# A change to a kernel

A Trainium2 kernel in raw Bass. Each change is traced through the code before it is run; then its result is given, and at the end why.

## The inputs

From the reference program:

~~~python
kernel_name = 'mk_decoder_postln_d2_seqx_r4_7a6aaf'
~~~

The reference program's inputs, by name, type and shape:

~~~text
x: float32 [8, 256, 256]
ctx_1024: float32 [8, 256, 256]
itok_BxSx64_0_2047: int32 [8, 256, 64]
mask_SxS_bc0: bool [256, 256]
L0_attn_w_qkv: float32 [768, 256]
L0_attn_w_o: float32 [256, 256]
L0_xattn_Wq: float32 [256, 256]
L0_xattn_Wk: float32 [256, 256]
L0_xattn_Wv: float32 [256, 256]
L0_xattn_hist_W: float32 [256, 512]
L0_xattn_hist_b: float32 [512]
L0_xattn_hist_ln_g: float32 [512]
L0_xattn_hist_ln_b: float32 [512]
L0_xattn_ctx_W1: float32 [512, 128]
L0_xattn_ctx_b1: float32 [128]
L0_xattn_ctx_W2: float32 [128, 1]
L0_xattn_ctx_b2: float32 [1]
L0_xattn_kg_W1: float32 [512, 256]
L0_xattn_kg_b1: float32 [256]
L0_xattn_kg_ln_g: float32 [256]
L0_xattn_kg_ln_b: float32 [256]
L0_xattn_kg_W2: float32 [256, 144]
L0_xattn_kg_b2: float32 [144]
L0_xattn_proj_W: float32 [256, 256]
L0_xattn_proj_b: float32 [256]
L0_ffn_norm1_w: float32 [256]
L0_ffn_norm2_w: float32 [256]
L0_ffn_Wq: float32 [256, 256]
L0_ffn_Wdkv: float32 [128, 256]
L0_ffn_Wuk: float32 [256, 128]
L0_ffn_Wuv: float32 [256, 128]
L0_ffn_Wo: float32 [256, 256]
L0_ffn_ln_g: float32 [128]
L0_ffn_ln_b: float32 [128]
L0_ffn_gate_w: float32 [4, 256]
L0_ffn_gate_b: float32 [4]
L0_ffn_W1: float32 [4, 1024, 256]
L0_ffn_b1: float32 [4, 1024]
L0_ffn_W2: float32 [4, 256, 1024]
L0_ffn_b2: float32 [4, 256]
L1_attn_qkv_w: float32 [768, 256]
L1_attn_qkv_b: float32 [768]
L1_attn_w1w: float32 [64, 256]
L1_attn_w2w: float32 [64, 256]
L1_attn_r1w: float32 [64, 256]
L1_attn_r2w: float32 [64, 256]
L1_attn_memv_w: float32 [256, 256]
L1_attn_memv_b: float32 [256]
L1_attn_memg_w: float32 [16, 256]
L1_attn_memg_b: float32 [16]
L1_attn_mem_scale: float32 [16]
L1_attn_iter_mix: float32 []
L1_attn_out_w: float32 [256, 256]
L1_attn_out_b: float32 [256]
L1_attn_decay_logits: float32 [16]
L1_xattn_W_q: float32 [256, 256]
L1_xattn_W_kv_down: float32 [128, 256]
L1_xattn_W_kv_up: float32 [512, 128]
L1_xattn_W_out: float32 [256, 256]
L1_ffn_W_Q: float32 [256, 256]
L1_ffn_W_K: float32 [256, 256]
L1_ffn_W_O: float32 [256, 256]
L1_ffn_W_inv: float32 [256, 256]
L1_ffn_V_fwd: float32 [8, 256, 64]
L1_ffn_W_fwd: float32 [8, 256, 64]
L1_ffn_U_fwd: float32 [8, 256, 64]
L1_ffn_b_fwd: float32 [8, 256]
L1_ffn_V_inv: float32 [8, 256, 64]
L1_ffn_W_inv_exp: float32 [8, 256, 64]
L1_ffn_U_inv: float32 [8, 256, 64]
L1_ffn_b_inv: float32 [8, 256]
L1_ffn_router_w1: float32 [256, 256]
L1_ffn_router_b1: float32 [256]
L1_ffn_router_w2: float32 [8, 256]
L1_ffn_router_b2: float32 [8]
L1_ffn_alpha_bi: float32 []
L1_ffn_expert_bias: float32 [8]
~~~

## The kernel

This version passes the check below. Parts that the changes do not touch are left out, as marked.

~~~python
from contextlib import ExitStack
from dataclasses import dataclass
import numpy as np
import concourse.bass as bass
from concourse import mybir
F32 = mybir.dt.float32
BF16 = mybir.dt.bfloat16
I32 = mybir.dt.int32
ALU = mybir.AluOpType
ACT = mybir.ActivationFunctionType
AX = mybir.AxisListType
P = 128
B, T, D = 8, 256, 256
TT = T // P
# ... lines 15 to 18 left out
NE, HID = 4, 1024
# ... lines 20 to 28 left out
LAY0 = [("wv", 512), ("wo", 512), ("xqkv", KT * 768), ("xproj", 512), ("mq", 512), ("mqs", 512), ("muks", D), ("mdkv", KT * LAT), ("mukv", 512),
        ("mo", 512), ("gate", KT * NE), ("w1w", KT * 64), ("w2w", KT * 64),
# ... lines 31 to 51 left out
class Group:
    batches: tuple
    first_tile: int
    tiles: int
    room: int
def grouped(parts):
    groups, tile = [], 0
    for part in parts:
        n = len(part) * T
        tiles = (n + NE * (P - 1)) // P
        groups.append(Group(tuple(part), tile, tiles, n // P))
        tile += tiles
    return groups
class Steps:
    def __init__(self, eng, own, count=None):
        self.eng, self.own, self.count, self.open = eng, own, {} if count is None else count, {}
    def post(self, ins, sem=None):
# ... lines 69 to 72 left out
        self.open[sem.name] = (sem, n)
        return ins
    def settle(self):
        for sem, n in self.open.values():
            self.eng.wait_ge(sem, n)
        self.open = {}
# ... lines 79 to 137 left out
def decoder(nc, x, ctxT, itok, hist, lay0, lay1, const, negm, feat, gate_d, kern_d, x4_d, q_d, k_d, out):
    with ExitStack() as ctx:
# ... lines 140 to 142 left out
        def S(name):
            if name not in names:
                names[name] = stages[-1].enter_context(nc.semaphore(name))
            return names[name]
# ... lines 147 to 159 left out
        queued = [S("gathered")] + [S(f"scattered{g}") for g in range(3)]
# ... lines 161 to 211 left out
        KC = haloU[:].rearrange("p h s c -> p (h s c)").rearrange("p (k a t) -> p k a t", k=KT, a=3)
# ... lines 213 to 234 left out
        Zg, Yt, YL = [Zb[0], Zb[1], Yb[0]], [Yb[1], held[0]], held[1]
# ... lines 236 to 303 left out
        def tiles(src):
# ... lines 305 to 374 left out
        def weave(main, n_main, aside, n_aside):
            done = 0
            for i in range(n_main):
                next(main)
                while done * n_main < (i + 1) * n_aside:
                    next(aside)
                    done += 1
        def braid(main, n_main, asides):
            done = [0] * len(asides)
            for i in range(n_main):
                if main is not None:
                    next(main)
                for j, (steps, n) in enumerate(asides):
                    while done[j] * n_main < (i + 1) * n:
                        next(steps)
                        done[j] += 1
        def alone(steps, n):
            for _ in range(n):
                next(steps)
        ORDER = [8 * k + 2 * j + e for k in range(KT) for e in range(2) for j in range(4)]
        PAIRS = H // 2
        def score_banks(mode):
            return {"conv": [SM[0], SM[1]], "near": [SM[0], SM[1], SC], "causal": [SM[0], SM[1], SC],
                    "tally": [SM[0], SM[1]], "count": [SM[0], SM[1]]}[mode]
        def causal_like(mode):
            return mode in ("causal", "tally", "near")
        def flip_lag(mode):
            return 1 if mode in ("near", "causal", "tally") else 2
# ... lines 403 to 406 left out
        def attention_pe(pe, mode, inst, nth, hs, KFd, between=None):
# ... lines 408 to 430 left out
            def scores(i):
# ... lines 432 to 434 left out
                if mode == "near" and i in (0, PAIRS // 2):
                    pe.wait_ge(S("kc_ready"), nth * 15 + (6 if i == 0 else 15))
                taps = range(3) if mode == "near" else (1,)
                for t in range(TT):
                    cols = P if half and t == 0 else T
                    o = region(mode, t) * T
                    for a in taps:
                        for s, h in pair:
                            keys = KC[strip(h), h // 8, a, 0:cols] if mode == "near" else KFd[strip(h), h // 8, 0:cols]
                            pe.matmul(banks[s % NB][:, o:o + cols], query(h, t, a), keys,
# ... lines 445 to 586 left out
                    act.activation(hs.queries[:, e, k, 1:T + 1], src[:, k, 1:T + 1], ACT.Copy,
                                   scale=factors[:, e:e + 1]).then_inc(hs.asked, 1)
        def attention_dve(dve, st, mode, inst, nth, hs, counts=None, between=None):
            base = inst * H
            banks = score_banks(mode)
            NB = len(banks)
            def mask_scores(s):
                if s >= 2:
                    dve.wait_ge(S("scores_ready"), base + s - 1)
                dve.wait_ge(S("raw_ready"), s + 1)
                st.post(dve.tensor_tensor(AM[s % 2][:, :, 1:T + 1], two(SC), notmask[:], ALU.mult), S("masked"))
            def near_diagonals(s):
                dve.wait_ge(S("scores_ready"), base + s + 1)
                dve.wait_ge(S("diag_ready"), nth * H + s + 1)
                blk = banks[s % NB][:, P - 1:3 * P]
                st.post(dve.tensor_tensor(blk, blk, diagonal(s), ALU.add), S("diag_used"))
                st.settle()
            def row_max(s):
                dve.wait_ge(S("scores_ready"), base + s + 1)
                st.post(dve.tensor_reduce(negmax[:, ORDER[s], :], two(banks[s % NB]), AX.X, ALU.max, negate=True), S("max_ready"))
            def weight(s):
                h = ORDER[s]
                n = base + s
                dve.wait_ge(S("exp_done"), n + 1)
                for t in range(TT):
                    st.post(dve.scalar_tensor_tensor(PR[n % 4][:, t, :], PR[n % 4][:, t, :], 1.0, counts[:, t, :],
                                                     ALU.mult, ALU.mult, accum_out=rsum[:, t, h:h + 1]), S("weighted"))
            lag = 1 if mode == "conv" else 0
            for i in range(attention_slots(mode)):
                for s in (2 * i, 2 * i + 1):
                    if mode == "conv" and s < H:
                        mask_scores(s)
                    if mode == "near" and s < H:
                        near_diagonals(s)
                    if lag <= s < H + lag:
                        row_max(s - lag)
                if mode == "count" and 1 <= i <= PAIRS:
                    weight(2 * i - 2)
                    weight(2 * i - 1)
                if between is not None:
                    between(i)
                if i == attention_slots(mode) - 1:
                    dve.wait_ge(S("exp_done"), base + H)
                    st.settle()
                    st.post(dve.reciprocal(hs.rinv[:], rsum[:]), S("rinv_ready"))
                yield
        def scale_dve(dve, st, ring, inst):
            bank = ring.take(dve)
            ring.release(st, dve.tensor_copy(rT[:], bank[0:H, 0:T]))
            yield
            bank = ring.take(dve)
            dve.wait_ge(oa_free, inst + 1)
            ring.release(st, dve.tensor_tensor(YT[:], two(bank), YT[:], ALU.mult))
            yield
        def idle(n):
            for _ in range(n):
                yield
        def clear_block(queued=()):
            sems = [s for s in names.values() if s not in queued]
            with nc.Block() as block:
                @block.sync
                def _(sp):
                    for s in sems[0::5]:
                        sp.sem_clear(s)
                @block.scalar
                def _(act):
                    for s in sems[1::5]:
                        act.sem_clear(s)
                @block.vector
                def _(dve):
                    for s in sems[2::5]:
                        dve.sem_clear(s)
                @block.gpsimd
                def _(pool):
                    for s in queued:
                        pool.dma_reset(range(s.num, s.num + 1))
                        pool.sem_clear(s)
                    for s in sems[3::5]:
                        pool.sem_clear(s)
                @block.tensor
# ... lines 667 to 673 stand in the diff
        HX = [PRS[:, n * 512:(n + 1) * 512].rearrange("p (k t) -> p k t", k=KT) for n in range(B)]
        EH = [big[:, i * 512:(i + 1) * 512] for i in range(4)]
        EHT = [big[:, 2048 + i * 1024:3072 + i * 1024].rearrange("p (k t) -> p k t", k=4) for i in range(2)]
        EG = [arena[:, RES + n * 1024:RES + (n + 1) * 1024].rearrange("p (t f) -> p t f", t=TT) for n in range(B)]
        A1 = [Y[:, i, :] for i in range(2)]
        GROUPS = ((0, 5), (5, 8))
        AWR = [Z[0:g1 - g0, i, :] for i, (g0, g1) in enumerate(GROUPS)]
        AWS = [small[0:g1 - g0, 8 + 4 * i:12 + 4 * i] for i, (g0, g1) in enumerate(GROUPS)]
        AWC = [XT[:, 0, 128 * i:128 * i + TT * (g1 - g0) ** 2].rearrange("p (t n) -> p t n", t=TT) for i, (g0, g1) in enumerate(GROUPS)]
        CCR = [(X if i else ZT)[0:g1 - g0].rearrange("p k t -> p (k t)") for i, (g0, g1) in enumerate(GROUPS)]
        LG = [SC, SM[1]]
        W2P = small[:, 100:116]
        KP = X2[0:B, 0, :]
        KG = X2[0:B, 1, :]
        KPT = YT[:, 0, 0:2 * B].rearrange("p (k b) -> p k b", k=2)
        K2 = YT[0:B, 1, 0:144]
        K2v = K2.rearrange("b (h n) -> b h n", n=9)
        KH = YT[0:H, 0, 64:64 + 72].rearrange("h (b n) -> h b n", b=B)
        PICK = Xin[0:B].rearrange("b t d -> b (t d)")
        PICK2 = CT[0:B].rearrange("b t d -> b (t d)")
        def pick(b):
            src = PICK if b < 4 else PICK2
            return src[:, b % 4 * P:(b % 4 + 1) * P]
        open_stage()
        with nc.Block() as block:
            hx = Ring([PJ[0], PJ[1], SM[0]], [S(f"hx_full{i}") for i in range(3)], [S(f"hx_free{i}") for i in range(3)])
            ht = Ring(PT, [S(f"ht_full{i}") for i in range(2)], [S(f"ht_free{i}") for i in range(2)])
            a1 = Ring([OA], [S("a1_full")], [S("a1_free")])
            ring = Ring(PJ, pj_full, pj_free)
            @block.sync
            def _(sp):
                w = HIST_AT["ctx_W1"][0]
                sp.dma_start(arena[:, HIST0:HIST0 + w], hist[:, 0:w]).then_inc(S("hist_w_in"), 16)
                sp.dma_start(HX[0], ctxT[0]).then_inc(S("ctx_in0"), 16)
                sp.dma_start(arena[:, HIST0 + w:HIST0 + HIST_N], hist[:, w:HIST_N]).then_inc(S("hist_in"), 16)
                sp.dma_start(HX[1], ctxT[1]).then_inc(S("ctx_in1"), 16)
                sp.dma_start(const_sb[:], const).then_inc(S("const_in"), 16)
                for n in range(2, B):
                    sp.dma_start(HX[n], ctxT[n]).then_inc(S(f"ctx_in{n}"), 16)
                sp.dma_start(mask_in, negm).then_inc(S("mask_in"), 16)
                sp.dma_start(arena[:, 0:RES], lay0[:, 0:RES]).then_inc(S("lay0_in"), 16)
                sp.wait_ge(S("zeroed"), 1)
                for rows_d in rows_of:
                    n = rows_d.shape[0] // P
                    sp.dma_start(rows_d.rearrange("(r p) d -> p r d", p=P), zeros.unsqueeze(1).broadcast_to([P, n, D])).then_inc(S("rows_clear"), 16)
                sp.wait_ge(S("mask_in"), 16)
                sp.wait_ge(S("lay0_in"), 16)
                sp.wait_ge(S("rows_clear"), 16 * len(rows_of))
                sp.wait_ge(S("flag_ready"), 1)
            @block.tensor
            def _(pe):
                W = k3(hist_w("hist_W"), KT)
                def project(n, t):
                    if t == 0:
                        pe.wait_ge(S(f"ctx_in{n}"), 16)
                    bank = hx.claim(pe)
                    for k in range(KT):
                        ins = pe.matmul(bank[:], HX[n][:, k, t * P:(t + 1) * P], W[:, k, :], start=k == 0, stop=k == 1)
                    hx.fill(ins)
                def turn(n):
                    pe.wait_ge(S("gelu_done"), TT * (n + 1))
                    for c2 in range(2):
                        bank = ht.claim(pe)
                        for cc in range(2):
                            for t in range(TT):
                                f = (2 * c2 + cc) * P
                                ins = pe.transpose(bank[:, cc * T + t * P:cc * T + (t + 1) * P], EG[n][:, t, f:f + P], ident)
                        ht.fill(ins)
                def hidden(n):
                    ht.moved(pe)
                    bank = a1.claim(pe)
                    for k in range(4):
                        ins = pe.matmul(bank[:, 0:T], k3(hist_w("ctx_W1"), 4)[:, k, :], EHT[n % 2][:, k, :],
                                        start=k == 0, stop=k == 3)
                    a1.fill(ins)
                def logit(n):
                    i = 0 if n < GROUPS[0][1] else 1
                    g0, g1 = GROUPS[i]
                    pe.wait_ge(S("a1_free"), n + 1)
                    if n == 0:
# ... lines 754 to 757 left out
                for n in range(B + 3):
                    if 0 <= n - 2 < B:
# ... lines 760 to 762 left out
                        turn(n - 2)
# ... lines 764 to 959 left out
            def _(act):
# ... lines 961 to 990 left out
                for j, bank in enumerate((SM[0], SM[1], SC)):
# ... lines 992 to 1011 left out
        def turn(pe, bank, src):
# ... lines 1013 to 1023 left out
        def open_pe(pe, i, bp):
# ... lines 1025 to 1046 left out
            bp.fill(turn(pe, bp.claim(pe), Xs[i % 2]), "act")
# ... lines 1048 to 1084 left out
        def keys_pe(pe, mode, i, bp):
# ... lines 1086 to 1091 left out
            if mode == "near":
# ... lines 1093 to 1102 left out
        def keys_act(act, sa, mode, i, b, bp):
# ... lines 1104 to 1112 left out
            if mode == "near":
# ... lines 1114 to 1117 left out
        def keys_dve(dve, st, mode, i, b, bp):
# ... lines 1119 to 1138 left out
            if mode == "near":
                dve.wait_ge(NEAR.asked, 4 * i + 1)
                for j, (i0, i1) in enumerate(((0, 1), (0, 2), (1, 2))):
                    st.post(dve.tensor_tensor(NP[j], QF[:, :, i0:i0 + T], KF[:, :, i1:i1 + T], ALU.mult), S("products"))
            yield
            if mode == "near":
# ... lines 1145 to 1152 left out
            if mode == "near":
# ... lines 1154 to 1158 left out
            if mode == "near":
# ... lines 1160 to 1167 left out
            if mode == "near":
# ... lines 1169 to 1184 left out
        def near_pool(pool, ps, mode, i):
# ... lines 1186 to 1215 left out
            for slot in range(attention_slots(mode)):
                for s in (2 * slot, 2 * slot + 1):
                    if s < H:
                        diagonal_rows(s) if mode == "near" else band_rows(s)
# ... lines 1220 to 1243 left out
        def join_pe(pe, i, inst, bm):
# ... lines 1245 to 1251 left out
            bm.fill(turn(pe, bm.claim(pe), XM), "dve")
            yield
        def join_dve(dve, st, i, inst, bm):
# ... lines 1255 to 1258 left out
            yield from layernorm_rmsnorm(dve, st, norm_m, token_tiles(X2s[i % 2]), token_tiles(XM), tiles(bank), w0("norm1"), 2 * i + 1, i + 1)
# ... lines 1260 to 1273 left out
        def turn_pe(pe, i, bm):
            bm.fill(row_block(pe, bm.claim(pe), XTm, k3(w0("mdkv"), 2), 0, LAT), "dve")
            yield
            for w in ("mq", "mqs"):
                bm.fill(columns(pe, bm.claim(pe), k3(w0(w), 2), XTm), "dve")
                yield
            pe.wait_ge(S("lat_ready"), 2 * (i + 1))
            bank = bm.claim(pe)
            for t in range(TT):
                ins = pe.transpose(bank[:, t * P:(t + 1) * P], lat[:, t, :], ident)
            bm.fill(ins, "act")
            yield
            for w in (w0("mukv")[:, 0:D], w0("muks")):
                bank = bm.claim(pe)
                for m in range(2):
                    ins = pe.matmul(bank[:, m * T:(m + 1) * T], w[:, m * P:(m + 1) * P], LT, start=True, stop=True)
                bm.fill(ins, "dve")
                yield
            bank = bm.claim(pe)
            for t in range(TT):
                ins = pe.matmul(bank[:, t * D:(t + 1) * D], LT[:, t * P:(t + 1) * P], w0("mukv")[:, D:2 * D],
                                start=True, stop=True)
            bm.fill(ins, "act")
            yield
        def turn_act(act, sm, i, bm):
            yield from idle(3)
            bank = bm.take(act, "act")
            bm.release(sm, act.activation(LT, bank[:, 0:T], ACT.Copy), "act")
            act.wait_ge(S("q_rotated"), i + 1)
            mask_queries(act, QFc, FINE, parq)
            yield
            yield from idle(2)
            if i == 0:
                act.wait_ge(S("values_clear"), 1)
            move_v_act_b(act, sm, bm, VSc)
            yield
        def turn_dve(dve, st, i, bm):
            bank = bm.take(dve, "dve")
            bm.release(st, dve.tensor_copy(lat, two(bank, LAT)), "dve")
            st.settle()
            variance(dve, st, norm_m, token_tiles(lat))
            yield
            def times(w, to):
                bank = bm.take(dve, "dve")
                bm.release(st, dve.tensor_tensor(to, two(bank), w.unsqueeze(1).broadcast_to([P, KT, T]), ALU.mult), "dve")
                st.settle()
            def total(dst):
                return dve.tensor_tensor(dst[:, :, 1:T + 1], dst[:, :, 1:T + 1], Y[:], ALU.add)
            times(w0("cos"), QFc[:, :, 1:T + 1])
            normalized(dve, st, norm_m, token_tiles(lat), token_tiles(lat), 2 * i + 2)
            st.settle()
            for t in range(TT):
                st.post(dve.tensor_tensor(lat[:, t, :], lat[:, t, :], w0("ln_g"), ALU.mult))
            st.settle()
            yield
            times(w0("sin"), Y[:])
            st.post(total(QFc), S("q_rotated"))
            for t in range(TT):
                st.post(dve.tensor_tensor(lat[:, t, :], lat[:, t, :], w0("ln_b"), ALU.add), S("lat_ready"))
            st.settle()
            yield
            yield
            times(w0("cos"), KFc[:, :, 1:T + 1])
            yield
            times(w0("sin"), Y[:])
            st.post(total(KFc), S("k_rotated"))
            st.settle()
            yield
            yield
        def turn_pool(pool, i):
            yield
            root_pool(pool, norm_m, 2 * i + 2)
            yield from idle(TURN - 1)
        def judge_pe(pe, i, inst, bp):
            yield from scaled_out_pe(pe, inst, FINE, bp)
            bank = bp.claim(pe)
            bp.fill(summed(pe, bank, X2s[i % 2], YTc, k3(w0("mo"), 2)), "dve")
            yield
            yield
        def judge_dve(dve, st, q, g, i, inst, bp):
# ... lines 1354 to 1360 stand in the diff
            for t in range(TT):
                st.post(dve.tensor_tensor(Yt[i % 2][:, t, :], bank[:, t * D:(t + 1) * D], X2s[i % 2][:, t, :], ALU.add), S("y_ready"))
            st.settle()
            bp.release(st, dve.memset(small[:, 6:7], 0.0), "dve")
            yield
        def judge_pool(pool, i):
            yield from idle(3)
            root_pool(pool, norm_e, i + 1)
            yield
        def judge_sp(sp, i, b):
            yield from idle(3)
            sp.wait_ge(S("y_ready"), 2 * (i + 1))
            sp.dma_start(x4_d[b].rearrange("o p t d -> (o p) t d"), Yt[i % 2][:]).then_inc(S(f"y_out{i % 2}"), 16)
            yield
        def fine_pe(pe, i, inst):
            pe.wait_ge(S("k_rotated"), i + 1)
            yield from attention_pe(pe, "causal", inst, i, FINE, KFc[:, :, 1:T + 1])
        def move_v_act_b(act, sa, bank_of, dst):
            bank = bank_of.take(act, "act")
            for t in range(TT):
                ins = act.activation(vs_diag(dst, t), head_cols(bank[:, t * D:(t + 1) * D]), ACT.Copy)
                bank_of.release(sa, ins, "act") if t == TT - 1 else sa.post(ins)
        def gate_pe(pe, i, bg):
            pe.wait_ge(S("zn_ready"), 2 * (i + 1))
            bg.fill(turn(pe, bg.claim(pe), Zg[i % len(Zg)]), "act")
            yield
            bank = bg.claim(pe)
            for t in range(TT):
                for k in range(KT):
                    ins = pe.matmul(bank[:, t * NE:(t + 1) * NE], ZT[:, k, t * P:(t + 1) * P],
                                    k3(w0("gate"), 2)[:, k, :], start=k == 0, stop=k == 1)
            bg.fill(ins, "dve")
            yield
            pe.wait_ge(S("onehot_ready"), i + 1)
            bank = bg.claim(pe)
            pe.matmul(bank[:, 0:2 * NE], k3(c("causal"), TT)[:, 0, 0:P], flat(onehot), start=True, stop=False,
                      skip_group_check=True)
            pe.matmul(bank[:, NE:2 * NE], ones[:, 0:P], onehot[:, 0, :], start=False, stop=True, skip_group_check=True)
            pe.matmul(bank[:, 2 * NE:3 * NE], ones[:, 0:P], onehot[:, 0, :], start=True, stop=False, skip_group_check=True)
            bg.fill(pe.matmul(bank[:, 2 * NE:3 * NE], ones[:, 0:P], onehot[:, 1, :], start=False, stop=True,
                              skip_group_check=True), "dve")
            yield
        def gate_act(act, sm, i, bg):
            bank = bg.take(act, "act")
            bg.release(sm, act.activation(ZT[:], two(bank), ACT.Copy), "act")
            yield
            yield
            yield
        first = gate_s[:, 0:NE]
        base = gate_s[:, NE:2 * NE]
        lg = gate_s[:, 8:16].rearrange("p (t e) -> p t e", t=TT)
        top = gate_s[:, 16:18]
        place = gate_s[:, 18:20]
        spot = gate_s[:, 24:32].rearrange("p (t e) -> p t e", t=TT)
        def gate_dve(dve, st, q, i, bg):
            yield
            bank = bg.take(dve, "dve")
            bg.release(st, dve.tensor_tensor(lg, two(bank, NE), w0("gate_b").unsqueeze(1).broadcast_to([P, TT, NE]),
                                             ALU.add), "dve")
            if i == q.batches[0]:
                st.post(dve.tensor_scalar(first, c("iota")[:, 0:NE], float(q.room * P), None, ALU.mult))
                st.post(dve.tensor_scalar(base, c("iota")[:, 0:NE], float(q.room * P), None, ALU.mult))
            st.settle()
            st.post(dve.tensor_reduce(top, lg, AX.X, ALU.max))
            st.settle()
            st.post(dve.tensor_tensor(onehot, lg, top.unsqueeze(2).broadcast_to([P, TT, NE]), ALU.is_equal))
            st.settle()
            st.post(dve.tensor_scalar(left[:, :, 1], onehot[:, :, 0], -1.0, 1.0, ALU.mult, ALU.add))
            st.settle()
            for e in range(1, NE):
                st.post(dve.tensor_tensor(onehot[:, :, e], onehot[:, :, e], left[:, :, e], ALU.mult),
                        S("onehot_ready") if e == NE - 1 else None)
                st.settle()
                if e < NE - 1:
                    st.post(dve.tensor_tensor(left[:, :, e + 1], left[:, :, e], onehot[:, :, e], ALU.subtract))
                    st.settle()
            yield
            bank = bg.take(dve, "dve")
            st.post(dve.tensor_tensor(spot, two(bank, NE), base.unsqueeze(1).broadcast_to([P, TT, NE]), ALU.add))
            st.settle()
# ... lines 1441 to 1448 left out
        def gate_pool(pool, g, i):
# ... lines 1450 to 1452 left out
            for t in range(TT):
                pool.indirect_dma_start(rows_of[g][:, :], bass.IndirectOffsetOnAxis(ap=slots_i[:, i, t:t + 1], axis=0),
                                        Zg[i % len(Zg)][:, t, :], None).then_inc(S(f"scattered{g}"), 16)
            yield
        def route_dve(dve, st, g, q):
            one = slice(0, 1)
            J, K = q.tiles, q.room
# ... lines 1460 to 1493 left out
        def loaded(sp, g, q, a, j):
            return nc.values_load(ids_i[0:1, g, a, j:j + 1], engines=[mybir.EngineType.SP], min_val=0, max_val=3 if a == 0 else 3 * q.room + q.tiles - 1,
                                  skip_runtime_bounds_check_because="counts of comparisons, bounded by their number")
# ... lines 1497 to 1522 left out
        def route_sp(sp, g, q):
            sp.wait_ge(S("routed"), g + 1)
            sp.wait_ge(S(f"scattered{g}"), 16 * TT * len(q.batches))
# ... lines 1526 to 1529 left out
        def tile_sp(sp, g, q, j):
# ... lines 1531 to 1533 left out
            if j + 2 < q.tiles:
                load_up(sp, g, q, j + 2)
            yield
            if j + 2 < q.tiles:
# ... lines 1538 to 1587 left out
        def tile_dve(dve, st, g, q, j, bg):
# ... lines 1589 to 1595 left out
            elif g:
                last = GROUPED[g - 1]
# ... lines 1598 to 1601 left out
        def finish_pe(pe, i, bg):
# ... lines 1603 to 1605 left out
            bg.fill(turn(pe, bg.claim(pe), OUT), "act")
# ... lines 1607 to 1653 left out
        def finish_pool(pool, g, q, i):
            if i == q.batches[0]:
                for p in range(2):
                    pool.wait_ge(S(f"ys_out{g}_{(q.first_tile + p) % 2}"), 16 * ((q.tiles + 1 - p) // 2))
            if i:
                pool.wait_ge(S("added"), i)
            for t in range(TT):
                pool.indirect_dma_start(GY[:, t, :], None, rows_of[g][:, :],
                                        bass.IndirectOffsetOnAxis(ap=slots_i[:, i, t:t + 1], axis=0)).then_inc(S("gathered"), 16)
            yield
            root_pool(pool, norm_b, i + 1)
            yield
            yield
            yield
            yield
        def finish_sp(sp, q, i, out_of):
            def fetch(k):
                sp.wait_ge(S(f"y_out{k % 2}"), 16 * (k // 2 + 1))
                sp.dma_start(YL[:], x4_d[out_of(k)].rearrange("o p t d -> (o p) t d")).then_inc(S("y_back"), 16)
            b = out_of(i)
            if i == q.batches[0]:
                if i:
                    sp.wait_ge(S("out_ready"), 2 * i)
                fetch(i)
            yield
            yield
            sp.wait_ge(S("out_ready"), 2 * (i + 1))
            sp.dma_start(x4_d[b].rearrange("o p t d -> (o p) t d"), OUT[:]).then_inc(S("x_out"), 16)
            if i + 1 in q.batches:
                fetch(i + 1)
            yield
            yield
            sp.wait_ge(S("fs_ready"), i + 1)
            for m in range(4):
                sp.dma_start(feat[b, m].rearrange("o q t -> (o q) t"),
                             FS[64 * (m % 2):64 * (m % 2) + 64, m // 2, :]).then_inc(S("feat_out"), 16)
            sp.wait_ge(S("gs_ready"), i + 1)
            sp.dma_start(gate_d[b].rearrange("o h t -> (o h) t"), GS[:]).then_inc(S("feat_out"), 16)
            yield
        def layer0_programs(block, mode, x_of, out_of, b_of):
            groups = GROUPED if mode == "near" else ALONE
            batches = B if mode == "near" else 1
            spots = {}
            for name, bank in (("p", PT[1]), ("m", PJ[0]), ("g", PJ[1])):
                spots[name] = (bank, {to: S(f"{name}_full_{to}") for to in ("act", "dve")},
                               {to: S(f"{name}_free_{to}") for to in ("act", "dve")})
            def group_of(i):
                return next(g for g, q in enumerate(groups) if i in q.batches)
            def near_inst(i):
                return 2 * i - 1 if i else 0
            def fine_inst(i):
                return 2 * i + 2 if i < batches - 1 else 2 * batches - 1
            SIZE = {"open": OPEN, "keys": KEYS, "join": JOIN, "turn": TURN, "judge": JUDGE, "gate": GATE,
                    "route": ROUTE, "finish": FINISH}
            def slots(plan):
                return sum(TILE * len(range(*what[2:5])) if what[0] == "tiles" else SIZE.get(what[0], what[1]) for what in plan)
            def schedule(attend, do):
                def steps(plan):
                    for what in plan:
                        yield from do(*what)
                def beside(*plans):
                    return [(steps(plan), slots(plan)) for plan in plans if plan]
                if mode == "conv":
                    for plan in ((("open", 0), ("keys", 0)),):
                        alone(steps(plan), slots(plan))
                    alone(attend(mode, 0, 0), attention_slots(mode))
                    plan = (("join", 0), ("turn", 0))
                    alone(steps(plan), slots(plan))
                    alone(attend("causal", 0, 1), attention_slots("causal"))
                    plan = (("judge", 0), ("gate", 0), ("route", 0), ("tiles", 0, 0, groups[0].tiles), ("finish", 0))
                    alone(steps(plan), slots(plan))
                    return
                def near(i, *plans):
                    braid(attend("near", i, near_inst(i)), attention_slots("near"), beside(*plans))
                def fine(i, *plans):
                    braid(attend("causal", i, fine_inst(i)), attention_slots("causal"), beside(*plans))
                def chains(*plans):
                    braid(None, max(slots(plan) for plan in plans), beside(*plans))
                chains((("open", 0), ("keys", 0)))
                near(0, (("open", 1),))
                chains((("keys", 1),), (("join", 0),))
                near(1, (("turn", 0),), (("open", 2),))
                fine(0, (("keys", 2),), (("join", 1),))
                near(2, (("turn", 1),), (("judge", 0), ("open", 3)))
                fine(1, (("keys", 3),), (("join", 2),), (("gate", 0),))
# ... lines 1739 to 1758 stand in the diff
                def attend(kind, i, inst):
                    yield from idle(attention_slots(kind))
                def do(what, n, *span):
                    if what == "open":
                        yield from open_sp(sp, n, x_of(n + 1) if n + 1 < batches else None)
                    elif what == "judge":
                        yield from judge_sp(sp, n, out_of(n))
                    elif what == "route":
                        yield from route_sp(sp, n, groups[n])
                    elif what == "tiles":
                        for j in range(*span[0:3]):
                            yield from tile_sp(sp, n, groups[n], j)
                    elif what == "finish":
                        yield from finish_sp(sp, groups[group_of(n)], n, out_of)
                    else:
                        yield from idle(SIZE.get(what, n))
                schedule(attend, do)
                sp.wait_ge(S("x_in"), 16 * batches)
                sp.wait_ge(S("feat_out"), 80 * batches)
                sp.wait_ge(S("x_out"), 16 * batches)
            @block.tensor
            def _(pe):
                bp, bm, bg = (Bank(*spots[name]) for name in ("p", "m", "g"))
                banks = {"p": bp, "m": bm, "g": bg}
                def attend(kind, i, inst):
                    if kind == "causal":
                        yield from fine_pe(pe, i, inst)
                    else:
                        yield from attention_pe(pe, kind, inst, i, NEAR, KF[:, :, 1:T + 1])
                def do(what, n, *span):
                    if what == "open":
                        yield from open_pe(pe, n, bp)
                    elif what == "keys":
                        yield from keys_pe(pe, mode, n, bp)
                    elif what == "join":
                        yield from join_pe(pe, n, near_inst(n), bm)
                    elif what == "turn":
                        yield from turn_pe(pe, n, bm)
                    elif what == "judge":
                        yield from judge_pe(pe, n, fine_inst(n), bp)
                    elif what == "gate":
                        yield from gate_pe(pe, n, banks[span[0]] if span else bg)
                    elif what == "tiles":
                        for j in range(*span[0:3]):
                            yield from tile_pe(pe, groups[n], j, banks[span[3]] if len(span) == 4 else bg)
                    elif what == "finish":
                        yield from finish_pe(pe, n, banks[span[0]] if span else bg)
                    else:
                        yield from idle(SIZE.get(what, n))
                schedule(attend, do)
            @block.vector
            def _(dve):
                bp, bm, bg = (Bank(*spots[name]) for name in ("p", "m", "g"))
                posted = {}
                sta, stp, stm, stg = (Steps(dve, S(f"dve_{name}"), posted) for name in ("a", "p", "m", "g"))
                banks, steps = {"p": bp, "m": bm, "g": bg}, {"p": stp, "m": stm, "g": stg}
                def attend(kind, i, inst):
                    yield from attention_dve(dve, sta, kind, inst, i, FINE if kind == "causal" else NEAR)
                def do(what, n, *span):
                    if what == "open":
                        yield from open_dve(dve, stp, n, bp)
                    elif what == "keys":
                        yield from keys_dve(dve, stp, mode, n, b_of(n), bp)
                    elif what == "join":
                        yield from join_dve(dve, stm, n, near_inst(n), bm)
                    elif what == "turn":
                        yield from turn_dve(dve, stm, n, bm)
                    elif what == "judge":
                        yield from judge_dve(dve, stp, groups[group_of(n)], group_of(n), n, fine_inst(n), bp)
                    elif what == "gate":
                        yield from gate_dve(dve, steps[span[0]] if span else stg, groups[group_of(n)], n, banks[span[0]] if span else bg)
                    elif what == "route":
                        yield from route_dve(dve, stg, n, groups[n])
                    elif what == "tiles":
                        for j in range(*span[0:3]):
                            bank, st = (banks[span[3]], steps[span[3]]) if len(span) == 4 else (bg, stg)
                            yield from tile_dve(dve, st, n, groups[n], j, bank)
                    elif what == "finish":
                        yield from finish_dve(dve, steps[span[0]] if span else stg, n, banks[span[0]] if span else bg)
                    else:
# ... lines 1839 to 1841 left out
            def _(pool):
# ... lines 1843 to 1849 left out
                def do(what, n, *span):
                    if what == "open":
                        yield from open_pool(pool, n)
                    elif what == "keys":
                        yield from keys_pool(pool, ps, mode, n, b_of(n))
                    elif what == "join":
                        yield from join_pool(pool, n)
                    elif what == "turn":
                        yield from turn_pool(pool, n)
                    elif what == "judge":
                        yield from judge_pool(pool, n)
                    elif what == "gate":
                        yield from gate_pool(pool, group_of(n), n)
                    elif what == "finish":
                        yield from finish_pool(pool, group_of(n), groups[group_of(n)], n)
                    elif what == "tiles":
# ... lines 1866 to 1870 left out
            def _(act):
# ... lines 1872 to 1877 left out
                def do(what, n, *span):
                    if what == "open":
                        yield from open_act(act, sp_, n, bp)
                    elif what == "keys":
                        yield from keys_act(act, sp_, mode, n, b_of(n), bp)
                    elif what == "turn":
                        yield from turn_act(act, sm, n, bm)
                    elif what == "gate":
                        yield from gate_act(act, steps[span[0]] if span else sg, n, banks[span[0]] if span else bg)
                    elif what == "tiles":
# ... lines 1888 to 1890 left out
                    elif what == "finish":
                        yield from finish_act(act, steps[span[0]] if span else sg, n, banks[span[0]] if span else bg)
                    elif what == "join":
# ... lines 1894 to 1899 left out
        with nc.If(differs == 0):
            with nc.Block() as block:
                layer0_programs(block, "near", lambda i: x[i], lambda i: slice(i + 1, i + 2), lambda i: i)
# ... lines 1903 to 1912 left out
        with nc.Block() as block:
# ... lines 1914 to 2147 left out
            def fold_act(act):
                for u, (_, both, (_, act_part)) in enumerate(folds):
# ... lines 2150 to 2210 left out
        def start_pe(pe, i, ba):
            pe.wait_ge(S(f"x_in{i % 2}"), 16 * (i // 2 + 1))
            ba.fill(turn(pe, ba.claim(pe), X1s[i % 2]), "act")
# ... lines 2214 to 2265 left out
        def middle_pe(pe, i, bj):
# ... lines 2267 to 2271 left out
            bj.fill(turn(pe, bj.claim(pe), X2r[i % 2]), "dve")
            yield
        def middle_dve(dve, st, i, bj):
            yield from scaled_out_dve(dve, st, tally_inst(i), TALLY, bj)
            bank = bj.take(dve, "dve")
            layernorm(dve, st, norm_a, token_tiles(X2r[i % 2]), tiles(bank), i + 1, S("x2_ready"))
# ... lines 2278 to 2340 left out
        def end_dve(dve, st, i, ba):
            yield from scaled_out_dve(dve, st, count_inst(i), COUNT, ba)
            bank = ba.take(dve, "dve")
            layernorm(dve, st, norm_e, token_tiles(Zb[i % 2]), tiles(bank), i + 1, S("z_ready"))
# ... lines 2345 to 2389 left out
        def feed_pe(pe, i, ba, bf):
            pe.wait_ge(S("z_ready"), TT * (i + 1))
            bf.fill(turn(pe, bf.claim(pe), Zb[i % 2]), "dve")
# ... lines 2393 to 2441 left out
        def feed_act(act, sm, i, ba, bf):
            yield
            for br, bank_of in enumerate((ba, bf)):
# ... lines 2445 to 2531 left out
        def layer1_schedule(attend, thread):
            begun = {}
            def steps(plan):
                for what, i, n in plan:
                    if (what, i) not in begun:
                        begun[what, i] = thread(what, i)
                    for _ in range(n):
                        next(begun[what, i])
# ... lines 2540 to 2542 left out
            def chains(*plans):
                braid(None, max(sum(n for _, _, n in plan) for plan in plans), beside(plans))
# ... lines 2545 to 2554 left out
            chains(opened(0))
            tally(0, (("hot", 0, HOT_FIRST + HOT_REST),))
            chains((("middle", 0, JOIN),), opened(1))
# ... lines 2558 to 2560 left out
            chains((("ask", B - 1, TURN),), fed(B - 3), ended(B - 2))
            count(B - 1, fed(B - 2))
            chains(fed(B - 2), ended(B - 1))
            chains((("feed", B - 1, 2 * FEED_PART),))
# ... lines 2565 to 2647 left out
def kernel(**inputs):
# ... lines 2649 to 2681 left out
    W.update({"wv": chunks(a["L0_attn_w_qkv"][512:].T), "wo": chunks(a["L0_attn_w_o"].T),
# ... lines 2683 to 2687 left out
              "gate": chunks(a[q + "gate_w"].T), "W1": chunks(a[q + "W1"].reshape(4096, 256).T),
# ... lines 2689 to 2764 left out
~~~

## The check

Each version is built for the chip and then run in the instruction-level simulator with its race detector on. The run must end, and the outputs must be finite and agree with the reference within bounds. A version can fail by a data race, a semaphore race, a deadlock, NaN or inf, wrong values, a read of memory that it has not written, or a refusal by the build. The simulator fills memory that was never written with NaN and refuses most reads of bytes that still belong to an earlier tile. The race detector takes semaphore waits and drains, with what follows from them, as order. Queue order serves between TensorE's matmuls and transposes, except in the row-tile case below; on another engine it does not order a compute instruction's write after an earlier compute instruction's read, whatever the distance. It also counts as data races, when nothing orders them, two engines on one PSUM bank and 32-partition quadrant, reads included; two matmuls from different row tiles of one tiling mode into one bank and quadrant; and two Pool instructions in which different Q7 cores both read or both write the same 16 partitions, the cores being counted from each operand's start partition. A wait on an engine's compute instruction covers its earlier compute instructions. Most reads of SBUF or PSUM bytes last written under another tensor's name are refused, padding included.

## Change 1, to the kernel above

~~~diff
--- before.py
+++ after.py
@@ -667,7 +667,7 @@
                 def _(pe):
                     for s in sems[4::5]:
                         pe.sem_clear(s)
-        GROUPED = grouped(((0, 1, 2), (3, 4, 5), (6, 7)))
+        GROUPED = grouped(((0, 1, 2, 3), (4, 5, 6), (7,)))
         ALONE = grouped(((0,),))
         rows_of = [nc.dram_tensor(f"rows{g}", ((3 * q.room + q.tiles) * P, D), F32, kind="Internal").ap() for g, q in enumerate(GROUPED)]
         zeros = OT[:, 0, 0:D]
@@ -1354,7 +1354,9 @@
             yield from scaled_out_dve(dve, st, inst, FINE, bp)
             bank = bp.take(dve, "dve")
             if i >= len(Zg):
-                dve.wait_ge(S(f"scattered{g - 1}"), 16 * TT * (i - q.batches[0] + 1))
+                earlier = i - len(Zg)
+                of = next(n for n, group in enumerate(GROUPED) if earlier in group.batches)
+                dve.wait_ge(S(f"scattered{of}"), 16 * TT * (earlier - GROUPED[of].batches[0] + 1))
             if i >= 2:
                 dve.wait_ge(S(f"y_out{i % 2}"), 16 * (i // 2))
             yield from rmsnorm(dve, st, norm_e, token_tiles(Zg[i % len(Zg)]), tiles(bank), w0("norm2"), i + 1, S("zn_ready"))
@@ -1739,20 +1741,20 @@
                 near(3, (("turn", 2),), (("judge", 1), ("open", 4)))
                 fine(2, (("keys", 4),), (("join", 3),), (("gate", 1),))
                 near(4, (("turn", 3),), (("judge", 2), ("open", 5)))
-                fine(3, (("keys", 5),), (("join", 4),), (("gate", 2), ("route", 0), ("rest", 3)))
-                near(5, (("turn", 4),), (("judge", 3), ("open", 6)), (("tiles", 0, 0, 3),))
-                fine(4, (("keys", 6),), (("join", 5),), (("gate", 3), ("tiles", 0, 3, 5)))
-                near(6, (("turn", 5),), (("judge", 4), ("open", 7)), (("tiles", 0, 5, 8),))
-                fine(5, (("keys", 7),), (("join", 6),), (("gate", 4), ("tiles", 0, 8, 9), ("finish", 0)))
-                near(7, (("turn", 6),), (("judge", 5),), (("finish", 1), ("finish", 2)))
-                fine(6, (("join", 7),), (("gate", 5), ("route", 1), ("rest", 4), ("tiles", 1, 0, 1)))
-                chains((("turn", 7),), (("judge", 6), ("gate", 6, "p")), (("tiles", 1, 1, 3),))
-                fine(7, (("tiles", 1, 3, 7, 2, "g"),), (("tiles", 1, 4, 7, 2, "m"),))
-                chains((("judge", 7), ("gate", 7, "p")), (("tiles", 1, 7, 9, 2, "g"),), (("tiles", 1, 8, 9, 2, "m"),))
-                chains((("route", 2),))
-                chains((("finish", 3, "p"), ("finish", 4, "p"), ("finish", 5, "p")), (("tiles", 2, 0, 7, 2, "g"),),
-                       (("tiles", 2, 1, 7, 2, "m"),))
-                chains((("finish", 6, "p"), ("finish", 7, "p")))
+                fine(3, (("keys", 5),), (("join", 4),), (("gate", 2),))
+                near(5, (("turn", 4),), (("judge", 3), ("open", 6)))
+                fine(4, (("keys", 6),), (("join", 5),), (("gate", 3), ("route", 0), ("rest", 3)))
+                near(6, (("turn", 5),), (("judge", 4), ("open", 7)), (("tiles", 0, 0, 3),))
+                fine(5, (("keys", 7),), (("join", 6),), (("gate", 4), ("tiles", 0, 3, 5)))
+                near(7, (("turn", 6),), (("judge", 5),), (("tiles", 0, 5, 8),))
+                fine(6, (("join", 7),), (("gate", 5), ("tiles", 0, 8, 10)))
+                chains((("turn", 7),), (("judge", 6), ("gate", 6, "p"), ("route", 1)), (("tiles", 0, 10, 11), ("finish", 0)))
+                fine(7, (("tiles", 1, 0, 7, 2, "g"),), (("tiles", 1, 1, 7, 2, "m"),), (("finish", 1, "p"), ("finish", 2, "p")))
+                chains((("judge", 7), ("gate", 7, "p"), ("route", 2)), (("tiles", 1, 8, 9, 2, "g"),),
+                       (("tiles", 1, 7, 9, 2, "m"), ("finish", 3, "m")))
+                chains((("finish", 4, "p"), ("finish", 5, "p"), ("finish", 6, "p")), (("tiles", 2, 0, 5, 2, "g"),),
+                       (("tiles", 2, 1, 5, 2, "m"),))
+                chains((("finish", 7, "p"),))
             @block.sync
             def _(sp):
                 sp.dma_start(Xin[:], x_of(0)).then_inc(S("x_in"), 16)
~~~

### Trace

1. The hunks in order.
- Hunk 1 regroups the batches from (0,1,2),(3,4,5),(6,7) to (0,1,2,3),(4,5,6),(7,). It touches `rows_of`, `first_tile`, `tiles`, `room`, the ranges in `loaded`, and the `ys_out` and `scattered` counts.
- Hunk 2 changes the wait in `judge_dve` before `Zg[i % 3]` is rewritten.
- Hunk 3 reorders the near-mode schedule from `fine(3)` on. It touches route, tiles and finish on banks p (`PT[1]`), m (`PJ[0]`) and g (`PJ[1]`).

2. Sizes from `grouped`.
- Group 0: n = 1024, tiles = 1532 // 128 = 11, room 8, first tile 0.
- Group 1: n = 768, tiles = 1276 // 128 = 9, room 6, first tile 11.
- Group 2: n = 256, tiles = 764 // 128 = 5, room 2, first tile 20.
- The old tiles were 9, 9, 7, which is also 25.
- Row blocks `3 * q.room + q.tiles` are 35, 27 and 11, which is 73. The old ones were 27, 27 and 19, also 73.
- The last expert starts at block 3 * room and needs at most room blocks. Since 11 >= 8, 9 >= 6 and 5 >= 2, it fits.
- The largest base, 3 * 8 * 128 = 3072, is exact in fp32.

3. Do the id table and the route scratch hold 11 tiles? `ids_i[0:1, g, a, j:j + 1]` now reaches j = 10 in group 0, where 8 was the highest. The declaration of `ids_i` and the body of `route_dve` are left out. The printed part takes `J, K = q.tiles, q.room`, so at least part of it follows the group. This stays open, as a build risk.

4. Does the new wait protect `Zg`? The last user of `Zg[i % 3]` is the scatter of batch i - 3.
- i = 3: earlier 0, group 0, 32.
- i = 4: `scattered0` >= 64.
- i = 5: `scattered0` >= 96.
- i = 6: earlier 3, `scattered0` >= 128.
- i = 7: earlier 4, group 1, `scattered1` >= 32.

Each batch posts two DMAs of 16 in `gate_pool`, so the counts name the right scatter. The old formula with `g - 1` would have broken at i = 3 (g = 0), and the new one covers that. In conv mode only i = 0 runs.

5. Can increments of a later batch meet these waits? The Trainium skill's DMA page warns that two DMAs in flight on one semaphore may fill each other's count. A wait at 32 on `scattered0` with batches 1 and 2 queued already occurs at judge 3 before the change. Judge 7 at `scattered1` >= 32 corresponds to the old judge 6 with the same number of gates queued. The start of `gate_pool`, lines 1450 to 1452, is left out, so whatever holds back the next scatter is not visible. Judges 4 to 7 bring the same kind of wait, at other values.

6. Are those scatters issued before the judges need them? Gate 0 is in `fine(1)`, gate 1 in `fine(2)`, gate 2 in `fine(3)`, gate 3 in `fine(4)` and gate 4 in `fine(5)`. Judge 3 is in `near(5)`, judge 4 in `near(6)`, judge 5 in `near(7)`, judge 6 in the `turn` 7 chain and judge 7 after `fine(7)`. Every needed gate lies in an earlier stage on every engine. No cycle arises here.

7. Does each route see exactly its group's counts? `gate_dve` resets `first` and `base` at `i == q.batches[0]`, that is at 0, 4 and 7. Route 0 follows gate 3 and precedes gate 4. Route 1 follows gate 6 in the same plan and precedes gate 7. Route 2 follows gate 7. `route_sp` waits for 128, 96 and 32 on the respective scatter semaphores. These match.

8. Step order between gate on p and route on g. Gate 6 uses `stp` and route 1 uses `stg`, so a missing settle at the gate's end would expose `base`. Gate 7 on p followed by route 2 on `stg` had that relation before. The gate's tail, lines 1441 to 1448, is left out.

9. Are the tiles complete and in order?
- Group 0: 0-2, 3-4, 5-7, 8-9, 10. That is eleven.
- Group 1: g takes 0, 2, 4, 6 and m takes 1, 3, 5 in `fine(7)`; then g takes 8 and m takes 7. That is nine.
- Group 2: g takes 0, 2, 4 and m takes 1, 3. That is five.

`load_up` of tile 8 comes from tile 6 and of tile 7 from tile 5, both in `fine(7)`.

10. Tile 8 against tile 7. The plan with tile 8 is listed first, so at i = 0 `braid` runs one step of tile 8 before the first step of tile 7. In the old schedule the same step of tile j always came before that of tile j + 1. Would a semaphore counted over both tiles stall? The visible ones, `ys_out{g}_{parity}` and the banks' full and free semaphores, are separate: tile 8 has (11 + 8) % 2 = 1 and tile 7 has 0. The tile bodies are largely left out, so a shared count is possible but not shown.

11. The output counts in `finish_pool`: group 0 needs (12 - p) // 2 = 6 and 5, group 1 needs 5 and 4, group 2 needs 3 and 2. The parity comes from `first_tile + p`, so the odd first tile 11 is handled. Finish 0 follows tile 10, finish 4 follows tiles 7 and 8, and finish 7 follows tile 4 of group 2.

12. The `YL` fetches. Finishes 0, 1 and 2 fetch 1, 2 and 3, and finish 3 fetches nothing because 4 is outside its group. Finish 4 waits for `out_ready` >= 8, which finish 3 in the earlier chain gives. Finish 7 waits for 14 in the same way. Fetch 3 needs `y_out1` >= 32 from judge 3, long past.

13. Bank sharing. In the `turn` 7 chain, m has turn, p has judge and gate, and g has tile 10 then finish 0. The PE's route only idles. In `fine(7)`, g and m carry tiles and p carries finish; the scores use SM and SC. In the judge 7 chain, p has judge and gate, g has tile 8, and m has tile 7 then finish 3. No bank is taken by two plans at once.

14. Does route 1 or 2 beside tiles or finish cause a cycle? The SP reaches `route_sp` late in its plan, after gate 6 or 7, while tile 10 or 8 had its loads issued earlier. The wait for `routed` depends on Vector steps placed no later. Scratch shared by route with finish or tiles would be a new race, since they never ran side by side; those buffers are in left-out lines.

15. Weighing. No fault is certain. The counts, groups, rows, banks and fetches agree. The riskiest new access is judge 6 rewriting `Zg[0]`, closed by `scattered0` >= 128. Remaining risks are the tile 8 before tile 7 order, route scratch beside finish, and fixed sizes for 11 tiles. The forecast is a pass, with moderate confidence.

Verdict before the run: it passes the check (chance of passing: 62 in 100).

### Result

The version failed with a semaphore race.

~~~text
SemaphoreRace: DVE (I-9498) waits for semaphore $102 scattered0 >= 32, which can be met by Pool (I-11311) (incremented it to 16), Pool (I-11314) (incremented it to 32) and also by Pool (I-11571) (incremented it to 80), Pool (I-11574) (incremented it to 96): on hardware the wait may pass after either.
~~~

## Trying a fix

The Vector wait is `judge_dve` at i = 3: earlier 0, group 0, count 32. Batch 0's two scatters bring `scattered0` to 16 and 32; those reaching 80 and 96 are batch 2's. Gate 2 runs in `fine(3)`, judge 3 in `near(5)`, so all can be in flight. Step 5 saw the old wait at 32 but not its surroundings: route 0, whose `route_sp` waited for 96, preceded judge 3, with tiles 0 to 2 beside it, so the Vector engine likely already followed all six increments. The third hunk moved route 0 behind gate 3. A repair can order later increments after the counted ones. Waiting in `gate_pool` before each later scatter does so for judges 3 to 7 in both groups, leaving their exact counts alone.

~~~diff
--- before.py
+++ after.py
@@ -1453,4 +1453,6 @@
             yield
             pool.wait_ge(S("placed"), i + 1)
+            if i > GROUPED[g].batches[0]:
+                pool.wait_ge(S(f"scattered{g}"), 16 * TT * (i - GROUPED[g].batches[0]))
             for t in range(TT):
                 pool.indirect_dma_start(rows_of[g][:, :], bass.IndirectOffsetOnAxis(ap=slots_i[:, i, t:t + 1], axis=0),
~~~

Pool now waits for 32, 64 and 96 in group 0 and 32 and 64 in group 1 before the next pair of scatters. Each count is met only by scatters already issued, so no cycle arises, and every uncounted increment follows the counted ones. Conv mode has only i = 0 and gains no wait. What remains is a hidden second fault: tile 8 stepping before tile 7, or route scratch beside tiles and finishes in left-out lines. A pass is slightly favoured. Chance of passing: 54 in 100.

The patched version passed the check.

The run confirms that ordering on Pool removes the race; the patched version was not run on a chip. It cures the fault, and `judge_dve` keeps its counts. Pool gives up overlapping one batch's scatters with the previous batch's in a group, and cannot start later work during the wait. The wait at 64 before batch 6 serves no judge. That tile waits ordered Vector before the change was a guess at left-out lines.

## Why change 1 failed

By the tools' rule, where DMAs share a semaphore, as these scatters do, an increment that a wait does not count must be ordered after the wait or after the increments it counted, unless an earlier wait or drain already puts it before the waiting engine. Before the change, the full-count wait in `route_sp`, likely carried to Vector by the tiles, protected this one. The Trainium skill's DMA page reports stale data on trn2 from DMAs sharing a semaphore. A chip could overwrite `Zg[0]` while it is still being read (not run).

The trace in hindsight. Step 5 met the right suspicion and cited the right warning, then set it aside because "A wait at 32 on `scattered0` with batches 1 and 2 queued already occurs at judge 3 before the change". It never asked what made that wait safe. `route_sp` prints the full-count wait, `16 * TT * len(q.batches)`, so the loss of a possible protection could be seen, although the waits that would carry it to Vector are in left-out lines. That full count became 128 and now includes gate 3. The last sentence of step 5 is also wrong about judge 6: its wait for 128 is the full count of `scattered0`, not a partial one.

Step 4 is false where it says that "the counts name the right scatter". In the failing version a count of 32 named no scatter while later DMAs on the same semaphore could be in flight; in the patched version the order on Pool makes it do so. Step 6 proved that gates 0 to 2 precede judge 3 and used this only against deadlock; it is also what puts batch 2's increments in reach. Step 15 then cited the closing line for judge 6, a full count, and passed over judge 3. The size, tile and output counts in steps 2, 7, 9 and 11 hold.

To carry over. When a schedule change moves a step that waits for a DMA semaphore's full count, recheck every partial-count wait on that semaphore: it is safe if each later increment on it is ordered after that wait or after the increments that the wait counts, or if an earlier wait already puts all of them before the waiting engine.
